# A change to a kernel

A Trainium2 kernel in Tile. Each change is traced through the code before it is run; then its result is given, and at the end why.

## The inputs

From the reference program:

~~~python
kernel_name = 'mk_recurrent_d2_jaxref_r8_d9c046'
~~~

The reference program's inputs, by name, type and shape:

~~~text
L0_attn_x: float32 [4, 1024, 128]
L0_attn_Wq: float32 [128, 128]
L0_attn_bq: float32 [128]
L0_attn_Wk: float32 [128, 128]
L0_attn_bk: float32 [128]
L0_attn_Wv: float32 [128, 128]
L0_attn_bv: float32 [128]
L0_attn_Wo: float32 [128, 128]
L0_attn_bo: float32 [128]
L0_attn_rel_table: float32 [255, 8]
L0_ffn_gate_w: float32 [128, 8]
L0_ffn_gate_b: float32 [8]
L0_ffn_expert_w: float32 [8, 128, 128]
L0_ffn_expert_b: float32 [8, 128]
L1_attn_Wq: float32 [128, 128]
L1_attn_Wk: float32 [128, 128]
L1_attn_Wv: float32 [128, 128]
L1_attn_Wo: float32 [128, 128]
L1_attn_lq1: float32 [8]
L1_attn_lk1: float32 [8]
L1_attn_lq2: float32 [8]
L1_attn_lk2: float32 [8]
L1_ffn_router_w: float32 [8, 128]
L1_ffn_w1: float32 [8, 256, 128]
L1_ffn_b1: float32 [8, 256]
L1_ffn_w2: float32 [8, 128, 256]
L1_ffn_b2: float32 [8, 128]
~~~

## The kernel

This version passes the check below. Parts that the changes do not touch are left out, as marked.

~~~python
import math
from contextlib import ExitStack
import concourse.bass as bass
import concourse.tile as tile
from concourse import mybir
from concourse._compat import with_exitstack
from concourse.masks import make_identity
# ... lines 8 to 13 stand in the diff
P = 128
NB = 4
NT = 8
S = NT * P
NH = 16
HD = 8
HG = 4
NG = NH // HG
NQ = 4
NE = 8
FF = 256
EPS = 1e-5
LAMBDA_INIT = 0.8 - 0.6 * math.exp(-0.3 * 6)
FMAX = 3.4028234663852886e38
FLOOR = -3.4028232635611926e38
MASK = -3.0e38
GW = 512
BW = 3 * P
# ... lines 32 to 37 stand in the diff
    nc = tc.nc
    keep = ctx.enter_context(tc.tile_pool(name="keep", bufs=1))
    kept = ctx.enter_context(tc.tile_pool(name="kept", bufs=1, space=bass.MemoryType.DRAM))
    x1d = [kept.tile([P, NT, P], F32, tag=f"x1d{b}", name=f"x1d{b}") for b in range(NB)]
    g1d = [kept.tile([P, NT, P], F32, tag=f"g1d{b}", name=f"g1d{b}") for b in range(NB)]
    flag = keep.tile([1, 1], I32, tag="flag", name="flag")
    with ExitStack() as inner:
# ... lines 45 to 49 left out
def both_layers(ctx, tc, a, out, x1d, g1d, flag):
    nc = tc.nc
    const = ctx.enter_context(tc.tile_pool(name="const", bufs=1))
    one = ctx.enter_context(tc.tile_pool(name="one", bufs=1))
    two = ctx.enter_context(tc.tile_pool(name="two", bufs=2))
    three = ctx.enter_context(tc.tile_pool(name="three", bufs=3))
    four = ctx.enter_context(tc.tile_pool(name="four", bufs=4))
    six = ctx.enter_context(tc.tile_pool(name="six", bufs=6))
    dram = ctx.enter_context(tc.tile_pool(name="dram", bufs=2, space=bass.MemoryType.DRAM))
    dconst = ctx.enter_context(tc.tile_pool(name="dconst", bufs=1, space=bass.MemoryType.DRAM))
    ps_t = ctx.enter_context(tc.tile_pool(name="ps_t", bufs=2, space=bass.MemoryType.PSUM))
# ... lines 61 to 63 left out
    def bank():
        return ps_m.tile([P, 512], F32, tag="bank", name="bank")
    def small(shape, tag, dtype=F32):
        return two.tile(shape, dtype, tag=tag, name=tag)
    def big(name, shape=(P, NT, P), dtype=F32):
        return four.tile(list(shape), dtype, tag="big", name=name)
    def over(t, shape):
        return t.unsqueeze(2).to_broadcast(shape)
# ... lines 72 to 75 left out
    def load(shape, tag, src, pool=None):
# ... lines 77 to 79 left out
    def transposed(dst, srcs, act=False):
        for k in range(0, len(srcs), 4):
            part = srcs[k : k + 4]
            ps = bank()
            for m, src in enumerate(part):
                nc.tensor.transpose(ps[:, m * P : (m + 1) * P], src, ident)
            (nc.scalar.copy if act else nc.vector.tensor_copy)(
                dst[:, k : k + len(part), :],
                ps[:, : len(part) * P].rearrange("p (m f) -> p m f", f=P),
            )
# ... lines 90 to 95 left out
    tables = []
    for lo, n, at in ((127, 128, 0), (0, 127, 128)):
        src = a["L0_attn_rel_table"][lo : lo + n, :]
# ... lines 99 to 102 left out
        nat = two.tile([P, 4, P], F32, tag="part", name="wnat")
# ... lines 104 to 123 left out
    nc.gpsimd.iota(
        order,
        pattern=[[1, NE]],
        base=-NE,
        channel_multiplier=0,
        allow_small_or_imprecise_dtypes=True,
    )
    def triangle(tag, pattern, channel):
        wide = one.tile([P, P], F32, tag="wide", name="wide")
        nc.gpsimd.memset(wide, 0.0)
        nc.gpsimd.affine_select(
            out=wide,
            in_=wide,
            compare_op=ALU.is_ge,
            fill=MASK,
            base=0,
            pattern=[[pattern, P]],
            channel_multiplier=channel,
        )
        t = const.tile([P, P], BF16, tag=tag, name=tag)
        nc.vector.tensor_copy(t, wide)
# ... lines 145 to 156 stand in the diff
            in_=flip,
            compare_op=ALU.not_equal,
            fill=1.0,
            base=-(P - 1),
            pattern=[[1, P]],
            channel_multiplier=1,
        )
        ps = bank()
        for n, at, nat in tables:
            rep = one.tile([n, NH, HD], F32, tag=f"relrep{at}", name="relrep")
            nc.vector.tensor_copy(rep, nat.unsqueeze(1).to_broadcast([n, NH, HD]))
            nc.tensor.matmul(
                ps[:, at : at + n],
                lhsT=rep.rearrange("p h d -> p (h d)"),
                rhs=flip[:n, P - n :],
# ... lines 172 to 177 left out
        nc.vector.tensor_tensor(bias_r, bk, rel[:, 254:255], ALU.add)
    def position_pieces():
        own = one.tile([NS, 3], F32, tag="own", name="own")
        nc.vector.tensor_reduce(
            own, ident[:NS, :NS].rearrange("p (s y d) -> p y s d", s=3, y=3), AX.XY, ALU.add
        )
        diff = one.tile([NS, 256], F32, tag="diff", name="diff")
        nc.vector.tensor_scalar(diff, rel[:NS, :], rel[:NS, 0:1], None, ALU.subtract)
        for y in range(3):
            piece = three.tile([NS, 256], BF16, tag="fpiece", name="fpiece")
            nc.vector.tensor_copy(piece, diff)
            if y < 2:
                nc.vector.tensor_tensor(diff, diff, piece, ALU.subtract)
            if y == 0:
                nc.vector.tensor_scalar(fs, piece, own[:, 0:1], None, ALU.mult)
            else:
                nc.vector.scalar_tensor_tensor(
                    fs, piece, own[:, y : y + 1], fs, ALU.mult, ALU.add
# ... lines 196 to 206 stand in the diff
        nc.sync.dma_start(
            nat[:, 0:2, :], a["L1_ffn_w1"][e].rearrange("(c p) h -> p c h", p=P)
        )
        nc.sync.dma_start(nat[:, 2:4, :], a["L1_ffn_w2"][e].rearrange("h (c f) -> h c f", f=P))
    def turn_expert(e):
        nat = raw.pop(e)
# ... lines 213 to 226 stand in the diff
            prod = small([P, HD], "lprod")
            nc.vector.tensor_tensor(prod, lv[2 * k], lv[2 * k + 1], ALU.mult)
            nc.vector.tensor_reduce(dots[:, k : k + 1], prod, AX.X, ALU.add)
        ex = one.tile([P, 2], F32, tag="lexp", name="lexp")
        nc.scalar.activation(ex, dots, AF.Exp)
        nc.vector.tensor_tensor(lam, ex[:, 0:1], ex[:, 1:2], ALU.subtract)
        nc.vector.tensor_scalar(lam, lam, LAMBDA_INIT, None, ALU.add)
    stacks = []
# ... lines 235 to 241 stand in the diff
    for m in range(2):
        t = const.tile([P, HG, GW], F32, tag=f"pos{m}", name=f"pos{m}")
        pos_tiles.append(t)
    skews = []
    for m in range(3):
        t = dconst.tile([P, HG, GW], F32, tag=f"skew{m}", name=f"skew{m}")
# ... lines 248 to 254 stand in the diff
        if clock[0] is None or n == 0:
            f()
        else:
            todo.setdefault(clock[0] + n, []).append(f)
    def constant_parts():
        row = big("row", (NR - NS, S), BF16)
        nc.vector.memset(row, 1.0)
        for pair in stacks:
            for t in pair:
                full = [NR - NS, HG, S]
                nc.scalar.dma_start(t[NS:NR], row.unsqueeze(1).to_broadcast(full))
        for t in pos_tiles:
# ... lines 267 to 272 stand in the diff
    class Sequence:
        def __init__(self, layer, b):
            self.layer, self.b, self.projected = layer, b, {}
    class Step:
        def __init__(self, q, g, t):
            self.q, self.g, self.t = q, g, t
            n = NT if q.layer == 0 else 2 * t + 2
# ... lines 280 to 283 left out
            self.pos, self.sp, self.mx = {}, {}, None
# ... lines 285 to 294 left out
    def inverse_root(r, v, n, pool=nc.gpsimd):
        pool.tensor_scalar(v, v, 1.0 / n, EPS, ALU.mult, ALU.add)
        n = v.shape[1]
        finite = one.tile([P, 64], F32, tag="finite", name="finite")[:, :n]
        pool.tensor_scalar(finite, v, FMAX, None, ALU.is_le)
        pool.tensor_scalar(v, v, FMAX, None, ALU.min)
        half = one.tile([P, 64], I32, tag="halved", name="halved")[:, :n]
        t = one.tile([P, 64], F32, tag="newton", name="newton")[:, :n]
        def guess():
            nc.vector.tensor_scalar(half, v.bitcast(I32), 1, None, ALU.logical_shift_right)
            nc.vector.tensor_scalar(
                r.bitcast(I32), half, -1.0, float(0x5F3759DF), ALU.mult, ALU.add
            )
        def refine():
            for _ in range(3):
                pool.tensor_tensor(t, r, r, ALU.mult)
                pool.tensor_tensor(t, t, v, ALU.mult)
# ... lines 312 to 319 stand in the diff
        q.xn = xn = big("xn")
        sq = big("sq")
        def centre():
            nc.vector.tensor_scalar(mean, mean, 1.0 / P, None, ALU.mult)
            nc.vector.tensor_tensor(xn, x, over(mean, full), ALU.subtract)
        nc.vector.tensor_reduce(mean, x, AX.X, ALU.add)
        after(1, centre)
# ... lines 327 to 333 stand in the diff
        half = range(4 * k, 4 * k + 4)
        transposed(q.xnT[:, 4 * k : 4 * k + 4, :], [q.xn[:, n, :] for n in half])
    def project(q, which, k):
        wt = layers[q.layer]
        flat = q.xnT.rearrange("p n t -> p (n t)")
        if k == 0:
            dsts = [big("QT" if which == 0 else "KT", (P, S))]
            if q.layer == 0 and which == 1:
                dsts.append(big("KR", (P, S)))
            q.projected[which] = dsts
        dsts = q.projected[which]
        cols = slice(k * 512, (k + 1) * 512)
        ps = bank()
        nc.tensor.matmul(ps, lhsT=wt[:, which, :], rhs=flat[:, cols], start=True, stop=True)
        if which == 0 and q.layer == 0:
            nc.vector.tensor_scalar(dsts[0][:, cols], ps, bq, HD**-0.5, ALU.add, ALU.mult)
        elif which == 0:
# ... lines 351 to 356 left out
    def values_of(q, blocks):
        wide, n = (HD + 1, NH) if q.layer == 0 else (2 * HD + 1, NH // 2)
# ... lines 359 to 363 left out
        ps = bank()
# ... lines 365 to 372 left out
        for m, k in enumerate(blocks):
            part = ps[:, m * VW : m * VW + P].rearrange("p (h d) -> p h d", h=n)
            dst = q.va[:, k, :, 1:]
            if q.layer == 0:
                bias = bv.rearrange("p (h d) -> p h d", h=n)
# ... lines 378 to 381 left out
        dst = q.lg[:, blocks[0] : blocks[-1] + 1, :]
        if q.layer == 0:
            full = [P, len(blocks), NE]
# ... lines 385 to 394 left out
    def split(q, which, engines=((nc.gpsimd.tensor_copy, nc.gpsimd),) * 2, width=S):
        if which == 0:
            q.qd = dram.tile([NH * QP * HD, S], BF16, tag="qd", name="qd")
            work = [(q.projected[0][0], q.qd, QP)]
        else:
# ... lines 400 to 403 left out
            work = [(x, d, 3) for x, d in zip(q.projected[1], q.kd)]
        slot, pace = 0, 2 - q.layer
        for (x, d, n), (copy, engine) in zip(work, engines):
            if q.layer == 1:
                after(slot, lambda x=x: sizes(q, which, x))
            view = d.rearrange("(h y d) t -> h y d t", y=n, d=HD)
            for lo in range(0, S, width):
                cols = slice(lo, lo + width)
                state = {"src": x[:, cols]}
                def piece(y, view=view[..., cols], n=n, state=state, copy=copy):
                    t = four.tile([P, S], BF16, tag="piece", name=f"piece{y}")
                    state["piece"] = t = t[:, :width]
                    copy(t, state["src"])
                    def store():
                        for at in range(y, n, 3):
                            nc.sync.dma_start(view[:, at], t)
                    after(2, store)
                def remainder(state=state, engine=engine):
                    if "rest" not in state:
                        state["rest"] = big("rest", (P, S))[:, :width]
                    engine.tensor_tensor(state["rest"], state["src"], state["piece"], ALU.subtract)
                    state["src"] = state["rest"]
                for y in range(3):
                    after(slot, lambda y=y, f=piece: f(y))
                    slot += pace
                    if y < 2:
                        after(slot, remainder)
                        slot += pace
# ... lines 432 to 438 stand in the diff
            lambda: nc.vector.tensor_tensor(at, lg, over(mx, full), ALU.is_equal),
            lambda: nc.vector.tensor_tensor(at, at, orders, ALU.mult),
            lambda: nc.vector.tensor_reduce(first, at, AX.X, ALU.min),
            lambda: nc.vector.tensor_tensor(hot, orders, over(first, full), ALU.is_equal),
        ]
        return mx, hot, work
    def route(q):
        full = [P, NT, NE]
        lg = q.lg
# ... lines 448 to 456 stand in the diff
                lambda: nc.vector.scalar_tensor_tensor(
                    rest, hot1, -FMAX, rest, ALU.mult, ALU.add
                ),
                *more,
                lambda: nc.vector.tensor_tensor(p2, m2, m1, ALU.subtract),
                lambda: nc.scalar.activation(p2, p2, AF.Exp),
# ... lines 463 to 474 stand in the diff
        ps = bank()
        for m in range(4):
            nc.tensor.transpose(ps[:NE, m * P : (m + 1) * P], q.w[:, 4 * k + m, :], ident)
        nc.vector.tensor_copy(q.wT[:, k * 512 : (k + 1) * 512], ps[:NE, :])
    def expert_bias(q, k):
        if k == 0:
            q.g = two.tile([P, NT, P], F32, tag="g", name="g")
        ps = bank()
# ... lines 483 to 494 left out
    def experts0(q, n, k):
        ps = bank()
        nc.tensor.matmul(
            ps,
            lhsT=q.xnT[:, n, :],
# ... lines 500 to 503 left out
        part = two.tile([P, 4, P], F32, tag="part", name="part")
        nc.vector.tensor_tensor(
            part,
            ps.rearrange("p (e f) -> p e f", f=P),
            over(q.w[:, n, 4 * k : 4 * k + 4], [P, 4, P]),
            ALU.mult,
        )
        def add():
            nc.gpsimd.tensor_tensor(part[:, 0:2], part[:, 0:2], part[:, 2:4], ALU.add)
# ... lines 513 to 563 stand in the diff
        after(1, lambda: nc.gpsimd.tensor_tensor(t, t, q.g, ALU.mult))
        after(2, lambda: nc.gpsimd.tensor_tensor(q.g, q.g, t, ALU.add))
        if q.layer == 1:
            after(5, lambda: nc.sync.dma_start(g1d[q.b], q.g))
    def load_keys(q, g):
        q.ks[g] = turn("ks", stacks)
        n = 0
        for t, d in zip(q.ks[g], q.kd):
            view = d.rearrange("(h r) t -> r h t", r=3 * HD)[:, g * HG : (g + 1) * HG, :]
            for s in range(3):
                after(n, lambda t=t, s=s, v=view: nc.sync.dma_start(t[24 * s : 24 * s + 24], v))
                n += 1
    def load_queries(st):
        q, g, t = st.q, st.g, st.t
        st.qs = six.tile([NR, HG, 2 * P], BF16, tag="qs", name="qs")
        view = q.qd.rearrange("(h r) t -> r h t", r=QP * HD)
        def rows(s):
# ... lines 581 to 588 left out
    def position_rows(st, m, k):
        if k == 0:
            st.pos[m] = two.tile([P, HG, BW], F32, tag="rows", name="rows")
        rows = st.pos[m]
        ps = bank()
# ... lines 594 to 606 left out
        skew = turn("skew", skews)
        st.pos[m] = (skew, rows)
# ... lines 609 to 617 left out
        skew, rows = st.pos[m]
        pos = turn("pos", pos_tiles)
        at, c0, n = (0, P, 2 * P) if i == 0 else (P, 0, 2 * P) if i == NT - 1 else (0, 0, BW)
# ... lines 621 to 634 left out
        st.pos[m] = pos
# ... lines 636 to 664 left out
    def score(ps, st, m, j, keys, lo, hi, start=True, stop=True):
# ... lines 666 to 675 left out
            st.sp[m] = four.tile([P, HG * BW + P], F32, tag="sp", name="sp")
        ps = ps_s.tile([P, 512], F32, tag="s", name="s")
# ... lines 678 to 690 left out
        ps = ps_s.tile([P, 512], F32, tag="s", name="s")
        at = 0
        for keys, run in zip(st.q.ks[st.g], runs):
# ... lines 694 to 706 left out
    def causal1(st, m, heads, lo, wide, slot, n):
        (keys,) = st.q.ks[st.g][:1]
        diagonal = lo + wide == n
        w = wide * P
        ps = ps_s.tile([P, 512], F32, tag="s", name="s")
# ... lines 712 to 714 left out
        for k, j in enumerate(heads):
            last = wide == 1 and j == heads[-1]
# ... lines 717 to 739 left out
        nc.scalar.activation(cols, cols, AF.Identity, bias=st.nm[:, m, j : j + 1])
    def split_maxima(st):
        st.m3 = four.tile([P, 2, 3, HG], BF16, tag="m3", name="m3")
        rest = four.tile([P, 2, HG], F32, tag="mrest", name="mrest")
        src = st.nm
        for y in range(3):
            nc.vector.tensor_copy(st.m3[:, :, y, :], src)
            if y < 2:
                nc.vector.tensor_tensor(rest, src, st.m3[:, :, y, :], ALU.subtract)
                src = rest
    def spread_maxima(st):
        ps = ps_s.tile([P, 512], F32, tag="s", name="turned_m")
        for m in range(2):
            nc.tensor.matmul(
                ps[: 3 * HG, m * P : (m + 1) * P],
# ... lines 755 to 759 left out
        mt = small([3 * HG, 2 * P], "mt", BF16)
        nc.vector.tensor_copy(mt, ps[: 3 * HG, : 2 * P])
        nc.sync.dma_start(st.qs[NS:NR], mt)
    def turned_scores(st, jb):
        q, t = st.q, st.t
        keys = q.ks[st.g]
        ps = ps_t.tile([P, HG, 2 * P], F32, tag="st", name="st")
        skip = P if q.layer and jb == 2 * t + 1 else 0
# ... lines 768 to 774 stand in the diff
            )
        m = jb - 2 * t
        for j in range(HG):
            if q.layer and m < 0:
                direct(j, 0, 0, 2)
            elif q.layer and j % 2 == 0:
                pair = (j, j + 1)
                for h in pair:
# ... lines 783 to 785 left out
                for h in pair:
                    direct(h, 0, m, m + 1, False, h == pair[1])
            if q.layer:
                continue
            away = [jb - 2 * t, jb - 2 * t - 1]
# ... lines 791 to 820 left out
        st.os = two.tile([P, 2 * P], F32, tag="os", name="os")
        nc.vector.tensor_copy(st.os, o_ps[:, : 2 * P])
    def finish_step(st):
# ... lines 824 to 826 left out
        ps = ps_s.tile([P, 512], F32, tag="s", name="turned")
# ... lines 828 to 831 left out
        rows = ps[:, : 2 * P].rearrange("p (m j w) -> p m j w", m=2, w=32)
# ... lines 833 to 845 left out
        both = small([P, 2, HG, 2 * HD], "both")
# ... lines 847 to 852 left out
        halves = both.rearrange("p m (h two) d -> p m h two d", two=2)
# ... lines 854 to 861 left out
        after(1, first_less_second)
    def norm_heads(q, groups, engine=nc.gpsimd):
        lo, n = groups[0] * 32, len(groups) * HG // 2
        rows = q.o[:, :, lo : lo + 16 * n].rearrange("p i (h d) -> p i h d", d=2 * HD)
        full = [P, NT, n, 2 * HD]
        sq = big("sq1")[:, :, : 16 * n].rearrange("p i (h d) -> p i h d", d=2 * HD)
        engine.tensor_tensor(sq, rows, rows, ALU.mult)
# ... lines 869 to 878 stand in the diff
            q.xr = big("xr")
            nc.sync.dma_start(q.xr, source(q))
        half = range(4 * k, 4 * k + 4)
        transposed(q.oT[:, 4 * k : 4 * k + 4, :], [q.o[:, n, :] for n in half])
    def output(q, k):
        ps = bank()
        for m in range(4):
# ... lines 886 to 892 left out
        half = slice(4 * k, 4 * k + 4)
        s = two.tile([P, 4, P], F32, tag="part", name="s_sb")
        part = ps.rearrange("p (m f) -> p m f", f=P)
        if q.layer == 0:
            nc.vector.tensor_tensor(s, part, bo.unsqueeze(1).to_broadcast([P, 4, P]), ALU.add)
        else:
            nc.vector.tensor_tensor(s, part, q.g[:, half, :], ALU.mult)
        def residual():
            engine = nc.vector if q is seqs[-1] else nc.gpsimd
            if q.layer == 0:
                engine.tensor_tensor(s, s, q.g[:, half, :], ALU.mult)
            engine.tensor_tensor(s, s, q.xr[:, half, :], ALU.add)
        def store():
            if q.layer == 0:
                nc.sync.dma_start(x1d[q.b][:, half, :], s)
            else:
                to = out[q.b, k * 512 : (k + 1) * 512, :]
                nc.sync.dma_start(to.rearrange("(n p) d -> p n d", p=P), s)
        after(1, residual)
        after(3, store)
# ... lines 913 to 919 stand in the diff
                st = Step(q, g, t)
                steps.append(st)
                begin.append(len(slots))
                slots += [(st, jb) for jb in st.blocks]
        q.last = len(slots)
    early = []
    def at(slot, f, where=None):
        slot = math.floor(slot)
        if slot < 0:
            early.append((slot, len(early), f))
        else:
            (todo if where is None else where).setdefault(slot, []).append(f)
    LEAD = {0: 5, 1: 7}
    RATE = {0: 2.0, 1: 2.0}
    due = float(len(slots))
    job_slots = []
    for n in reversed(range(len(steps))):
        st = steps[n]
# ... lines 938 to 943 left out
    for n, jobs, times in reversed(job_slots):
        st = steps[n]
        q = st.q
        first = times[0]
# ... lines 948 to 962 left out
        for m, end in ((0, times[cut - 1]), (1, times[-1])):
            at(end + 1, lambda st=st, m=m: maxima(st, m))
            if q.layer == 0:
                for j in range(HG):
                    at(end + 1 + j, lambda st=st, m=m, j=j: lower(st, m, j))
        at(times[-1] + 1, lambda st=st: split_maxima(st))
        s = math.floor(times[-1]) + 3
        at(s, lambda st=st: spread_maxima(st), urgent)
    def prepare(q):
        work = [(lambda: load_x(q), False), (lambda: layernorm(q), False)]
        work += [(lambda k=k: transpose_xn(q, k), True) for k in range(2)]
        for which in range(2):
            work += [(lambda w=which, k=k: project(q, w, k), True) for k in range(2)]
            work.append((lambda w=which: split(q, w), False))
        for blocks in (range(0, 3), range(3, 6), range(6, 8)):
            work.append((lambda blocks=blocks: values_of(q, blocks), True))
        return work
    def gates(q):
        work = [(lambda: route(q), False)]
        work += [(lambda k=k: turn_route(q, k), True) for k in range(2)]
        work += [(lambda k=k: expert_bias(q, k), True) for k in range(2)]
        if q.layer == 0:
# ... lines 985 to 996 stand in the diff
        n = sum(uses for _, uses in work)
        k = 0
        places = []
        for f, uses in work:
            s = free[min(len(free) * k // n, len(free) - 1)]
            at(s, f)
            places.append(s)
            if uses:
                taken.add(s)
                k += 1
        return places
    load_x(seqs[0])
    position_table()
    layernorm(seqs[0], nc.vector)
    first = prepare(seqs[0])
    for f, _ in first[2:6]:
        f()
    on_two = (nc.scalar.copy, nc.vector)
    split(seqs[0], 0, (on_two,), S // 2)
    for f, _ in first[7:9]:
        f()
    position_pieces()
    constant_parts()
# ... lines 1020 to 1031 stand in the diff
        elif q.layer:
# ... lines 1033 to 1039 stand in the diff
            banked = [(f, True) for f in work]
            turned, queries, keys, values = banked[2:4], work[4:7], work[7:10], banked[10:]
            queries = [(queries[0], True), (queries[1], True), (queries[2], False)]
            keys = [(keys[0], True), (keys[1], True), (keys[2], False)]
            if q.layer == 0:
# ... lines 1045 to 1061 stand in the diff
            if k == 2:
                extra.append((layer1_smalls, True))
            for s, e in zip(spread_over(q.first + 20, q.last, extra), some):
                at(s - 5, lambda e=e: load_expert(e))
    for _, _, f in sorted(early, key=lambda x: x[:2]):
        f()
    with tc.manual_schedule():
        last = None
        s = 0
        while s < len(slots) or any(k >= s for k in todo) or last:
            clock[0] = s
            ready = None
            if s < len(slots):
                st, jb = slots[s]
                ready = (st, jb, *turned_scores(st, jb))
            search = searches.get(s, [])
            half = (len(search) + 1) // 2
            for f in search[:half] + urgent.get(s, []):
                f()
            if last:
                weigh(*last)
                st, jb = last[:2]
# ... lines 1084 to 1086 left out
            last = ready
# ... lines 1088 to 1091 left out
    ps = bank()
# ... lines 1093 to 1097 left out
def guarded_layer1(ctx, tc, a, out, x1d, g1d):
    nc = tc.nc
    one = ctx.enter_context(tc.tile_pool(name="g_one", bufs=1))
    two = ctx.enter_context(tc.tile_pool(name="g_two", bufs=2))
# ... lines 1102 to 1105 left out
    def bank():
        return ps_1.tile([P, 512], F32, tag="g_bank", name="g_bank")
    def keep(shape, tag):
        return one.tile(shape, F32, tag="g_" + tag, name="g_" + tag)
    def pair(shape, tag):
        return two.tile(shape, F32, tag="g_" + tag, name="g_" + tag)
    def over(t, shape):
        return t.unsqueeze(2).to_broadcast(shape)
# ... lines 1114 to 1117 left out
    def transposed(dst, srcs):
        for k in range(0, len(srcs), 4):
            part = srcs[k : k + 4]
            ps = bank()
            for m, src in enumerate(part):
                nc.tensor.transpose(ps[:, m * P : (m + 1) * P], src, ident)
            nc.vector.tensor_copy(
                dst[:, k : k + len(part), :],
                ps[:, : len(part) * P].rearrange("p (m f) -> p m f", f=P),
            )
# ... lines 1128 to 1134 left out
        both = pair([P, 2, HD], "lv")
        for m, name in enumerate((u, v)):
            nc.sync.dma_start(both[:, m, :], a["L1_attn_" + name].partition_broadcast(P))
        prod = pair([P, HD], "lprod")
# ... lines 1139 to 1146 left out
        full = [P, NT, P]
# ... lines 1148 to 1154 left out
        xn = keep(full, "xn")
        nc.vector.tensor_tensor(xn, x, over(mean, full), ALU.subtract)
        sq = keep(full, "sq")
# ... lines 1158 to 1160 left out
        nc.scalar.activation(var, var, AF.Sqrt, bias=eps, scale=1.0 / P)
        rstd = pair([P, NT], "rstd")
        nc.vector.reciprocal(rstd, var)
        nc.vector.tensor_tensor(xn, xn, over(rstd, full), ALU.mult)
        xnT = keep(full, "xnT")
# ... lines 1166 to 1168 left out
        for m, dst in ((0, QT), (1, KT)):
# ... lines 1170 to 1266 left out
        rows = o_all.rearrange("p i h d -> p (i h) d")
        n = NT * NH // 2
        wide = [P, n, 2 * HD]
        nc.gpsimd.tensor_tensor(sq.rearrange("p i (h d) -> p (i h) d", d=2 * HD), rows, rows, ALU.mult)
        ms = pair([P, n], "ms")
# ... lines 1272 to 1274 left out
        nc.scalar.activation(ms, ms, AF.Sqrt, bias=eps, scale=1.0 / (2 * HD))
# ... lines 1276 to 1320 left out
    (shape, dtype), = _OUTS
# ... lines 1322 to 1328 left out
~~~

## The check

Each version is built for the chip and then run in the instruction-level simulator with its race detector on. The run must end, and the outputs must be finite and agree with the reference within bounds. A version can fail by a data race, a semaphore race, a deadlock, NaN or inf, wrong values, a read of memory that it has not written, or a refusal by the build. The simulator fills memory that was never written with NaN and refuses most reads of bytes that still belong to an earlier tile. Tile gives a tile its slot at its first write; tiles of one tag take their slots in the order in which the code first writes them, while other ready work may be reordered; a deadlock over slots is found when the kernel is built.

## Change 1, to the kernel above

~~~diff
--- before.py
+++ after.py
@@ -8,6 +8,7 @@
 F32 = mybir.dt.float32
 BF16 = mybir.dt.bfloat16
 I32 = mybir.dt.int32
+U32 = mybir.dt.uint32
 AF = mybir.ActivationFunctionType
 ALU = mybir.AluOpType
 AX = mybir.AxisListType
@@ -32,6 +33,9 @@
 NS = 72
 NR = 75
 VW = P + NE
+PT = 2 * NT + NE - 1
+TRASH = PT * P
+WR = 4 * P + 2
 QP = 5
 @with_exitstack
 def tile_two_layers(ctx: ExitStack, tc: tile.TileContext, a: dict, out: bass.AP):
@@ -145,12 +149,40 @@
         return t
     mask_q = triangle("mask_q", -1, 1)
     mask_k = triangle("mask_k", 1, -1)
+    onesb = const.tile([P, P], BF16, tag="onesb", name="onesb")
+    nc.gpsimd.memset(onesb, 1.0)
+    before = const.tile([P, P], BF16, tag="before", name="before")
+    up_to = const.tile([P, NE, NE], F32, tag="up_to", name="up_to")
+    nc.gpsimd.memset(up_to, 1.0)
+    tiles_at = const.tile([P, PT], F32, tag="tiles_at", name="tiles_at")
+    own_row = const.tile([P, 1], F32, tag="own_row", name="own_row")
+    for t, pattern, step in ((tiles_at, [[1, PT]], 0), (own_row, [[0, 1]], 1)):
+        nc.gpsimd.iota(
+            t,
+            pattern=pattern,
+            base=0,
+            channel_multiplier=step,
+            allow_small_or_imprecise_dtypes=True,
+        )
+    for t, src, pattern, channel, base in (
+        (before, onesb, [[1, P]], -1, -1),
+        (up_to, up_to, [[1, NE], [-1, NE]], 0, 0),
+    ):
+        nc.gpsimd.affine_select(
+            out=t,
+            in_=src,
+            compare_op=ALU.is_ge,
+            fill=0.0,
+            base=base,
+            pattern=pattern,
+            channel_multiplier=channel,
+        )
     rel = const.tile([P, 256], F32, tag="rel", name="rel")
     bias_l = const.tile([P, 1], F32, tag="bias_l", name="bias_l")
     bias_r = const.tile([P, 1], F32, tag="bias_r", name="bias_r")
     fs = const.tile([NS, 256], BF16, tag="fs", name="fs")
     def position_table():
-        flip = const.tile([P, P], F32, tag="flip", name="flip")
+        flip = one.tile([P, P], F32, tag="wide", name="flip")
         nc.gpsimd.memset(flip, 0.0)
         nc.gpsimd.affine_select(
             out=flip,
@@ -196,11 +228,9 @@
                 )
     b1n = load([2 * NE, P], "b1n", a["L1_ffn_b1"].rearrange("e (c p) -> (e c) p", p=P), one)
     rn = load([NE, P], "rn", a["L1_ffn_router_w"], one)
-    b1t = const.tile([P, 2 * NE], F32, tag="b1t", name="b1t")
     lam = const.tile([P, 1], F32, tag="lam", name="lam")
     lv = [spread(f"L1_attn_{v}", HD) for v in ("lq1", "lk1", "lq2", "lk2")]
-    w1d = dconst.tile([P, 2 * NE, P], F32, tag="w1d", name="w1d")
-    w2d = dconst.tile([P, 2 * NE, P], F32, tag="w2d", name="w2d")
+    wd = dconst.tile([NE * P, WR], F32, tag="wd", name="wd")
     raw = {}
     def load_expert(e):
         raw[e] = nat = one.tile([P, 4, P], F32, tag="wn", name="w1n")
@@ -213,14 +243,16 @@
         t = two.tile([P, 4, P], F32, tag="part", name="w1t")
         transposed(t, [nat[:, m, :] for m in range(4)])
         def store():
-            nc.sync.dma_start(w1d[:, 2 * e : 2 * e + 2, :], t[:, 0:2, :])
-            nc.sync.dma_start(w2d[:, 2 * e : 2 * e + 2, :], t[:, 2:4, :])
+            nc.sync.dma_start(wd[e * P : (e + 1) * P, : 4 * P], t.rearrange("p m f -> p (m f)"))
         after(1, store)
     def layer1_smalls():
         ps = bank()
         nc.tensor.transpose(ps[:, : 2 * NE], b1n, ident[: 2 * NE, : 2 * NE])
         nc.tensor.transpose(ps[:, 32 : 32 + NE], rn, ident[:NE, :NE])
+        b1t = one.tile([P, 2 * NE], F32, tag="b1t", name="b1t")
         nc.vector.tensor_copy(b1t, ps[:, : 2 * NE])
+        b1d = wd.rearrange("(e p) w -> p e w", p=P)[:, :, 4 * P :]
+        after(1, lambda: nc.sync.dma_start(b1d, b1t.rearrange("p (e c) -> p e c", c=2)))
         nc.vector.tensor_copy(wvs[1][:, P:], ps[:, 32 : 32 + NE])
         dots = one.tile([P, 2], F32, tag="dots", name="dots")
         for k in range(2):
@@ -235,7 +267,7 @@
     for m in range(2):
         pair = []
         for side in "lr":
-            t = const.tile([NR, HG, S], BF16, tag=f"ks{side}{m}", name=f"ks{side}{m}")
+            t = const.tile([P, HG, S], BF16, tag=f"ks{side}{m}", name=f"ks{side}{m}")
             pair.append(t)
         stacks.append(pair)
     pos_tiles = []
@@ -248,7 +280,16 @@
         skews.append(t)
     o_ps = ps_o.tile([P, 512], F32, tag="o", name="o")
     nc.vector.memset(o_ps, 0.0)
-    turns = {"ks": 0, "pos": 0, "skew": 0}
+    turns = {"ks": 0, "pos": 0, "skew": 0, "weights": 0, "picked": 0}
+    xnd = [dconst.tile([S, P], F32, tag=f"xnd{m}", name=f"xnd{m}") for m in range(2)]
+    xsd = [dconst.tile([TRASH + P, P], F32, tag=f"xsd{m}", name=f"xsd{m}") for m in range(2)]
+    ysd = [dconst.tile([TRASH + P, P], F32, tag=f"ysd{m}", name=f"ysd{m}") for m in range(2)]
+    spare = [t.rearrange("p h v -> p (h v)") for t in pos_tiles]
+    spare += [stacks[m][1].rearrange("p h t -> p (h t)").bitcast(F32) for m in range(2)]
+    weight_tiles = [t[:, m * WR : (m + 1) * WR] for m in range(3) for t in spare]
+    picked_tiles = [
+        t[:, 3 * WR + m * P : 3 * WR + (m + 1) * P] for m in range(3) for t in spare
+    ]
     todo, urgent, searches, taken = {}, {}, {}, set()
     clock = [None]
     def after(n, f):
@@ -267,6 +308,12 @@
             nc.gpsimd.memset(t[:, :, BW:], 0.0)
         for t in skews:
             nc.scalar.dma_start(t[:, :, 0:P], pos_tiles[0][:, :, BW:])
+    def zero_pairs():
+        zero = pos_tiles[0][:, 0:1, BW:].to_broadcast([P, PT + 1, P])
+        for t in xsd:
+            nc.scalar.dma_start(t.rearrange("(n p) d -> p n d", p=P), zero)
+        for t in ysd:
+            nc.scalar.dma_start(t[TRASH:], pos_tiles[0][:, 0, BW:])
     def turn(what, tiles):
         turns[what] += 1
         return tiles[(turns[what] - 1) % len(tiles)]
@@ -312,8 +359,8 @@
                 pool.tensor_scalar(t, t, -0.5, 1.5, ALU.mult, ALU.add)
                 pool.tensor_tensor(r, r, t, ALU.mult)
             pool.tensor_tensor(r, r, finite, ALU.mult)
-        after(1, guess)
-        after(2, refine)
+        after(2, guess)
+        after(3, refine)
     def layernorm(q, square=nc.gpsimd):
         x, full = q.x, [P, NT, P]
         mean, var, rstd = (small([P, NT], t) for t in ("mean", "var", "rstd"))
@@ -327,7 +374,10 @@
         after(2, lambda: square.tensor_tensor(sq, xn, xn, ALU.mult))
         after(5, lambda: nc.vector.tensor_reduce(var, sq, AX.X, ALU.add))
         after(6, lambda: inverse_root(rstd, var, P))
-        after(10, lambda: nc.vector.tensor_tensor(xn, xn, over(rstd, full), ALU.mult))
+        after(11, lambda: nc.vector.tensor_tensor(xn, xn, over(rstd, full), ALU.mult))
+        if q.layer == 1:
+            q.xnd = xnd[q.b % 2].rearrange("(n p) d -> p n d", p=P)
+            after(12, lambda: nc.sync.dma_start(q.xnd, xn))
     def transpose_xn(q, k):
         if k == 0:
             q.xnT = two.tile([P, NT, P], F32, tag="xnT", name="xnT")
@@ -432,7 +482,7 @@
     def first_max(lg, tag):
         full = [P, NT, NE]
         mx, first = small([P, NT], tag + "mx"), small([P, NT], tag + "first")
-        at, hot = small(full, tag + "at"), small(full, tag + "hot")
+        at, hot = one.tile(full, F32, tag="r_at", name="r_at"), small(full, tag + "hot")
         orders = order.unsqueeze(1).to_broadcast(full)
         work = [
             lambda: nc.vector.tensor_reduce(mx, lg, AX.X, ALU.max),
@@ -448,9 +498,9 @@
         m1, hot1, work = first_max(lg, "r1")
         q.w = hot1
         if q.layer == 1:
-            rest = small(full, "rest8")
+            rest = one.tile(full, F32, tag="rest8", name="rest8")
             m2, hot2, more = first_max(rest, "r2")
-            p1, p2 = small([P, NT], "p1"), small([P, NT], "p2")
+            q.p1, q.p2 = p1, p2 = small([P, NT], "p1"), small([P, NT], "p2")
             work += [
                 lambda: nc.vector.tensor_scalar(rest, hot1, -1.0, 1.0, ALU.mult, ALU.add),
                 lambda: nc.vector.tensor_tensor(rest, rest, lg, ALU.mult),
@@ -463,12 +513,80 @@
                 lambda: nc.vector.tensor_scalar(p1, p2, 1.0, None, ALU.add),
                 lambda: nc.vector.reciprocal(p1, p1),
                 lambda: nc.vector.tensor_tensor(p2, p2, p1, ALU.mult),
+                *pair_rows(q, hot1, hot2),
                 lambda: nc.vector.tensor_tensor(hot1, hot1, over(p1, full), ALU.mult),
                 lambda: nc.vector.tensor_tensor(hot2, hot2, over(p2, full), ALU.mult),
                 lambda: nc.vector.tensor_tensor(hot1, hot1, hot2, ALU.add),
             ]
         for n, f in enumerate(work):
-            after(n, f)
+            after(n // 2 if q.layer else n, f)
+    def pair_rows(q, hot1, hot2):
+        full = [P, NT, NE]
+        tiny = lambda shape, tag, dtype=F32: one.tile(shape, dtype, tag=tag, name=tag)
+        both = tiny([P, NT + 1, NE], "r_both", BF16)
+        count, tiles, less = tiny([P, NE], "r_n"), tiny([P, NE], "r_tiles", I32), tiny([P, NE], "r_less")
+        end, prod, row = tiny([P, NE], "r_end"), tiny(full, "r_at"), tiny(full, "rest8")
+        sums = tiny([P, NT], "r_sum")
+        where, which = tiny([P, PT, NE], "r_where", BF16), tiny([P, PT], "r_which")
+        q.rows = [small([P, NT], f"rows{m}", U32) for m in range(2)]
+        q.weight_rows = small([P, PT], "wrows", U32)
+        ahead = []
+        def counted():
+            ps = bank()
+            ahead.append(ps[:, : (NT + 1) * NE].rearrange("p (n e) -> p n e", e=NE))
+            nc.tensor.matmul(
+                ps[:, : (NT + 1) * NE],
+                lhsT=before,
+                rhs=both.rearrange("p n e -> p (n e)"),
+                start=True,
+                stop=False,
+            )
+            for n in range(NT):
+                nc.tensor.matmul(
+                    ahead[0][:, n + 1 :, :],
+                    lhsT=onesb,
+                    rhs=both[:, n : n + 1, :].to_broadcast([P, NT - n, NE]),
+                    start=False,
+                    stop=(n == NT - 1),
+                )
+            nc.vector.tensor_scalar(tiles, ahead[0][:, NT, :], P - 1.0, None, ALU.add)
+            nc.vector.tensor_copy(row, ahead[0][:, :NT, :])
+        many = [P, PT, NE]
+        work = [
+            lambda: nc.vector.memset(both[:, NT, :], 0.0),
+            lambda: nc.vector.tensor_tensor(both[:, :NT, :], hot1, hot2, ALU.add),
+            counted,
+            lambda: nc.vector.tensor_scalar(tiles, tiles, 7, None, ALU.logical_shift_right),
+            lambda: nc.vector.tensor_copy(count, tiles),
+            lambda: nc.vector.tensor_tensor(
+                prod, up_to, count.unsqueeze(1).to_broadcast(full), ALU.mult
+            ),
+            lambda: nc.vector.tensor_reduce(end, prod, AX.X, ALU.add),
+            lambda: nc.vector.tensor_scalar(less, count, -1.0, -float(PT), ALU.mult, ALU.add),
+            lambda: nc.vector.tensor_tensor(less, less, end, ALU.add),
+            lambda: nc.vector.scalar_tensor_tensor(
+                row, less.unsqueeze(1).to_broadcast(full), float(P), row, ALU.mult, ALU.add
+            ),
+        ]
+        for hot, rows in zip((hot1, hot2), q.rows):
+            work += [
+                lambda hot=hot: nc.vector.tensor_tensor(prod, hot, row, ALU.mult),
+                lambda: nc.vector.tensor_reduce(sums, prod, AX.X, ALU.add),
+                lambda rows=rows: nc.vector.tensor_scalar(
+                    rows, sums, float(TRASH), None, ALU.add
+                ),
+            ]
+        return work + [
+            lambda: nc.vector.tensor_tensor(
+                where,
+                tiles_at.unsqueeze(2).to_broadcast(many),
+                end.unsqueeze(1).to_broadcast(many),
+                ALU.is_ge,
+            ),
+            lambda: nc.vector.tensor_reduce(which, where, AX.X, ALU.add),
+            lambda: nc.vector.tensor_scalar(which, which, NE - 1.0, float(P), ALU.min, ALU.mult),
+            lambda: nc.vector.tensor_scalar(q.weight_rows, which, own_row, None, ALU.add),
+        ]
     def turn_route(q, k):
         if k == 0:
             q.wT = one.tile([NE, S], F32, tag="wT", name="wT")
@@ -513,51 +631,80 @@
             for m in range(2):
                 nc.gpsimd.tensor_tensor(q.g[:, n, :], q.g[:, n, :], part[:, m], ALU.add)
         after(1, add)
-    def expert_tables():
-        w1t = pos_tiles[0].rearrange("p h (c f) -> p (h c) f", f=P)
-        w2t = pos_tiles[1].rearrange("p h (c f) -> p (h c) f", f=P)
-        nc.sync.dma_start(w1t, w1d)
-        nc.sync.dma_start(w2t, w2d)
-        return w1t, w2t
-    def hidden(q, half, e):
-        w1t, _ = q.tables
-        ps = ps_t.tile([P, 2, 512], F32, tag="st", name="hid_ps")
-        h = four.tile([P, 2, 512], F32, tag="sp", name="hid")
-        for c in range(2):
+    def gather(dst, src, rows):
+        nc.gpsimd.indirect_dma_start(
+            out=dst,
+            out_offset=None,
+            in_=src,
+            in_offset=bass.IndirectOffsetOnAxis(ap=rows, axis=0),
+            bounds_check=src.shape[0] - 1,
+            oob_is_err=False,
+        )
+    def load_tokens(q, k):
+        q.again = one.tile([P, 4, P], F32, tag="wn", name="again")
+        nc.sync.dma_start(q.again, q.xnd[:, 4 * k : 4 * k + 4, :])
+    def sort_tokens(q, n, m):
+        to = xsd[q.b % 2]
+        nc.gpsimd.indirect_dma_start(
+            out=to,
+            out_offset=bass.IndirectOffsetOnAxis(ap=q.rows[m][:, n : n + 1], axis=0),
+            in_=q.again[:, n % 4, :],
+            in_offset=None,
+            bounds_check=to.shape[0] - 1,
+            oob_is_err=False,
+        )
+    def tiles_of(k):
+        return range(4 * k, min(4 * k + 4, PT))
+    def load_weights(q, n):
+        q.weights[n] = turn("weights", weight_tiles)
+        gather(q.weights[n], wd, q.weight_rows[:, n : n + 1])
+    def load_pairs(q, k):
+        q.pairs[k] = two.tile([P, 8, P], F32, tag="rows", name="pairs")
+        view = xsd[q.b % 2].rearrange("(n p) d -> p n d", p=P)
+        nc.sync.dma_start(q.pairs[k][:, 0:4, :], view[:, 4 * k : 4 * k + 4, :])
+    def turn_pairs(q, k):
+        t = q.pairs[k]
+        n = len(tiles_of(k))
+        transposed(t[:, 4 : 4 + n, :], [t[:, m, :] for m in range(n)])
+    def hidden(q, k):
+        x = q.pairs.pop(k)
+        ps = ps_t.tile([P, 4, 2, P], F32, tag="st", name="hid_ps")
+        q.hid[k] = h = four.tile([P, 4, 2, P], F32, tag="sp", name="hid")
+        both = [(m, n, c) for m, n in enumerate(tiles_of(k)) for c in range(2)]
+        for m, n, c in both:
             nc.tensor.matmul(
-                ps[:, c, :],
-                lhsT=w1t[:, 2 * e + c, :],
-                rhs=q.xnT[:, 4 * half : 4 * half + 4, :].rearrange("p n t -> p (n t)"),
+                ps[:, m, c, :],
+                lhsT=q.weights[n][:, c * P : (c + 1) * P],
+                rhs=x[:, 4 + m, :],
                 start=True,
                 stop=True,
             )
-        for c in range(2):
-            nc.scalar.activation(
-                h[:, c, :], ps[:, c, :], AF.Gelu, bias=b1t[:, 2 * e + c : 2 * e + c + 1]
-            )
-        q.hid[half, e] = h
-    def experts1(q, half, e):
-        _, w2t = q.tables
-        h = q.hid.pop((half, e))
+        for m, n, c in both:
+            bias = q.weights[n][:, 4 * P + c : 4 * P + c + 1]
+            nc.scalar.activation(h[:, m, c, :], ps[:, m, c, :], AF.Gelu, bias=bias)
+    def results(q, k):
+        h = q.hid.pop(k)
         ps = bank()
-        for m in range(4):
+        n = len(tiles_of(k))
+        for m, at in enumerate(tiles_of(k)):
             for c in range(2):
                 nc.tensor.matmul(
                     ps[:, m * P : (m + 1) * P],
-                    lhsT=h[:, c, m * P : (m + 1) * P],
-                    rhs=w2t[:, 2 * e + c, :],
+                    lhsT=h[:, m, c, :],
+                    rhs=q.weights[at][:, (2 + c) * P : (3 + c) * P],
                     start=(c == 0),
                     stop=(c == 1),
                 )
-        part = two.tile([P, 4, P], F32, tag="part", name="part")
-        nc.vector.tensor_tensor(
-            part,
-            ps.rearrange("p (m f) -> p m f", f=P),
-            q.w[:, 4 * half : 4 * half + 4, e : e + 1].to_broadcast([P, 4, P]),
-            ALU.mult,
-        )
-        acc = q.g[:, 4 * half : 4 * half + 4, :]
-        after(1, lambda: nc.gpsimd.tensor_tensor(acc, acc, part, ALU.add))
+        y = two.tile([P, 4, P], F32, tag="part", name="y_sb")
+        nc.vector.tensor_copy(y[:, :n, :], ps[:, : n * P].rearrange("p (m f) -> p m f", f=P))
+        view = ysd[q.b % 2].rearrange("(n p) d -> p n d", p=P)
+        after(1, lambda: nc.sync.dma_start(view[:, 4 * k : 4 * k + n, :], y[:, :n, :]))
+    def pick(q, n, m):
+        y = turn("picked", picked_tiles)
+        gather(y, ysd[q.b % 2], q.rows[m][:, n : n + 1])
+        p = (q.p1, q.p2)[m][:, n : n + 1]
+        g = q.g[:, n, :]
+        after(5, lambda: nc.vector.scalar_tensor_tensor(g, y, p, g, ALU.mult, ALU.add))
     def gate(q):
         t = big("tanh")
         nc.scalar.activation(t, q.g, AF.Tanh, scale=0.5)
@@ -768,7 +915,7 @@
         def direct(j, side, lo, hi, start=True, stop=True):
             nc.tensor.matmul(
                 ps[:, j, lo * P : hi * P],
-                lhsT=keys[side][:, j, jb * P : (jb + 1) * P],
+                lhsT=keys[side][:NR, j, jb * P : (jb + 1) * P],
                 rhs=st.qs[:, j, lo * P : hi * P],
                 start=start,
                 stop=stop,
@@ -869,10 +1016,10 @@
         ms, rms = (small([P, NT * NH // 2], t)[:, : NT * n] for t in ("ms", "rms"))
         by_head = [t.rearrange("p (i h) -> p i h", h=n) for t in (ms, rms)]
         many = by_head[1].unsqueeze(3).to_broadcast(full)
-        after(2, lambda: nc.vector.tensor_reduce(by_head[0], sq, AX.X, ALU.add))
-        after(3, lambda: inverse_root(rms, ms, 2 * HD, engine))
-        after(6, lambda: engine.tensor_scalar(rms, rms, 1.0 - LAMBDA_INIT, None, ALU.mult))
-        after(7, lambda: nc.vector.tensor_tensor(rows, rows, many, ALU.mult))
+        after(4, lambda: nc.vector.tensor_reduce(by_head[0], sq, AX.X, ALU.add))
+        after(5, lambda: inverse_root(rms, ms, 2 * HD, engine))
+        after(9, lambda: engine.tensor_scalar(rms, rms, 1.0 - LAMBDA_INIT, None, ALU.mult))
+        after(12, lambda: nc.vector.tensor_tensor(rows, rows, many, ALU.mult))
     def turn_o(q, k):
         if k == 0:
             q.oT = big("oT")
@@ -913,7 +1060,7 @@
     seqs = [Sequence(layer, b) for layer in range(2) for b in range(NB)]
     steps, begin, slots = [], [], []
     for q in seqs:
-        q.ks, q.hid = {}, {}
+        q.ks, q.hid, q.pairs, q.weights = {}, {}, {}, {}
         q.first = len(slots)
         for g in range(NG):
             for t in range(NQ):
@@ -985,12 +1132,6 @@
             work += [
                 (lambda n=n, k=k: experts0(q, n, k), True) for n in range(NT) for k in range(2)
             ]
-        else:
-            for half in range(2):
-                for e0 in range(0, NE, 4):
-                    some = range(e0, e0 + 4)
-                    work.append((lambda h=half, s=some: [hidden(q, h, e) for e in s], False))
-                    work += [(lambda h=half, e=e: experts1(q, h, e), True) for e in some]
         return work + [(lambda: gate(q), False)]
     def spread_over(lo, hi, work):
         free = [s for s in range(lo, hi) if s not in taken]
@@ -1020,12 +1161,8 @@
     split(seqs[0], 1, ((nc.gpsimd.tensor_copy, nc.gpsimd), on_two))
     for f, _ in first[10:]:
         f()
-    big_tables = []
+    zero_pairs()
     for k, q in enumerate(seqs):
-        if q.layer == 1:
-            if q.b == 0:
-                at(q.first, lambda: big_tables.append(expert_tables()))
-            at(q.first + 1, lambda q=q: setattr(q, "tables", big_tables[0]))
         if q is seqs[-1]:
             at(q.last - 16, lambda q=q: norm_heads(q, range(NG - 1)))
             at(q.last + 3, lambda q=q: norm_heads(q, [NG - 1], nc.vector))
@@ -1033,7 +1170,32 @@
             at(q.last + 3, lambda q=q: norm_heads(q, range(NG)))
         tail = [(lambda q=q, m=m: turn_o(q, m), True) for m in range(2)]
         tail += [(lambda q=q, m=m: output(q, m), True) for m in range(2)]
-        spread_over(q.last + (11 if q.layer else 9), q.last + (20 if q.layer else 28), tail)
+        spread_over(q.last + (16 if q.layer else 9), q.last + (25 if q.layer else 28), tail)
+    def sorted_experts(q):
+        first = q.first
+        for k in range(2):
+            at(first - 17 + 11 * k, lambda k=k: load_tokens(q, k))
+            for n in range(8):
+                slot = first - 14 + 11 * k + n
+                at(slot, lambda n=4 * k + n // 2, m=n % 2: sort_tokens(q, n, m))
+        for n in range(PT):
+            at(first + 4 + n + 10 * (n // 8), lambda n=n: load_weights(q, n))
+        places = []
+        for r in range(3):
+            start = first + 8 + 18 * r
+            pair = [k for k in (2 * r, 2 * r + 1)]
+            for m, k in enumerate(pair):
+                at(start + m, lambda k=k: load_pairs(q, k))
+            places += spread_over(
+                start + 4, start + 9, [(lambda k=k: turn_pairs(q, k), True) for k in pair]
+            )
+            at(start + 9, lambda pair=pair: [hidden(q, k) for k in pair])
+            spread_over(
+                start + 10, start + 17, [(lambda k=k: results(q, k), True) for k in pair]
+            )
+        for n in range(2 * NT):
+            at(first + 65 + n, lambda n=n: pick(q, n // 2, n % 2))
+        at(first + 65 + 2 * NT + 6, lambda: gate(q))
     for k, q in enumerate(seqs):
         if k + 1 < len(seqs):
             work = [f for f, _ in prepare(seqs[k + 1])]
@@ -1045,17 +1207,25 @@
                 at(q.first + 24, work[0])
                 at(q.first + 28, work[1])
                 spread_over(q.first + 43, q.first + 54, turned + keys)
+                if seqs[k + 1].layer:
+                    spread_over(q.first + 54, q.first + 66, values)
                 spread_over(q.first + 76, q.first + 84, queries)
-                spread_over(q.first + 54, q.last - 24, values)
+                if not seqs[k + 1].layer:
+                    spread_over(q.first + 54, q.last - 24, values)
             else:
-                at(q.first + 6, work[0])
-                at(q.first + 13, work[1])
-                spread_over(q.first + 25, q.last - 30, turned + keys + queries + values)
+                at(q.first, work[0])
+                at(q.first + 6, work[1])
+                spread_over(q.first + 18, q.first + 44, turned + values + keys + queries)
         work = gates(q)
-        at(q.first - (24 if q.layer else 12) if k else 2, work[0][0])
-        end = q.last - 14 if q is seqs[-1] else q.last - 4
-        spread_over(q.first + (4 if k else 8), end, work[1:-1])
-        at(end + 7, work[-1][0])
+        if q.layer:
+            at(q.first - 40, work[0][0])
+            sorted_experts(q)
+            spread_over(q.first + 1, q.first + 20, work[1:-1])
+        else:
+            at(q.first - 12 if k else 2, work[0][0])
+            end = q.last - 4
+            spread_over(q.first + (4 if k else 8), end, work[1:-1])
+            at(end + 7, work[-1][0])
         if 1 <= k < NB:
             some = range(3 * k - 3, min(3 * k, NE))
             extra = [(lambda e=e: turn_expert(e), True) for e in some]
~~~

### Trace

1. Hunks in order.
- `U32`, `PT`=23, `TRASH`=2944, `WR`=514.
- Constants `onesb`, `before`, `up_to`, `tiles_at`, `own_row`. `flip` moves to tag `wide`.
- `w1d`/`w2d` become `wd` [1024, 514], and `b1t` is stored into it.
- `ks*` tiles get 128 partitions.
- DRAM `xnd`, `xsd`, `ysd`, views `weight_tiles` and `picked_tiles`, and `zero_pairs`.
- `inverse_root`, `layernorm` and `norm_heads` get later slots. `xn` is stored.
- Router scratch moves to pool `one`, and `pair_rows` is added.
- Dense experts become scatter, grouped matmuls and gather.
- `direct` slices `:NR`. The job slots are rearranged.

2. Spare views. `pos_tiles` hold 4*512 = 2048 fp32. A right key tile holds 4*1024 bf16, which is 2048 fp32 after `bitcast(F32)`. Weights take 3*514 = 1542 columns, picks end at 1542+384 = 1926, so both fit. There are 12 of each. Does layer 1 still read these tiles? Its visible calls use `direct(j, 0, ...)` and `st.q.ks[st.g][:1]`, side 0 only, and `KR` exists only for `q.layer == 0`. The first weight load comes at first+4 of layer 1, after the last layer-0 slot.

3. Partitions 75 to 127 of the key tiles are unwritten in layer 0. `direct` reads `[:NR]`. The bodies of `score` and `causal1` are left out, so their slices cannot be seen.

4. `before`: value j - p - 1 >= 0, so it is 1 where j > p. As lhsT it gives an exclusive count over tokens. The first matmul covers 72 columns with `start=True`. Trip n=0 adds column block 0 to blocks 1..8, n=4 adds block 4 to 5..8, n=7 adds block 7 to block 8. All later writes hit columns whose bits the first one set, and nothing else enters that bank meanwhile. The Trainium skill's PSUM page states that matmuls without the first flag add where the bit is set. Block 8 starts as `memset(both[:, NT, :], 0.0)` and ends as the total. The values are 0/1 in bf16 and sum in fp32, hence exact.

5. Tile counts: (count+127) >> 7 on an I32 tile. `up_to` is 1 where e >= e', so `end` is an inclusive sum. `less` = end - count - 23. `row` = less*128 + rank. A chosen entry plus 2944 gives (end-count)*128 + rank. A token with no choice gives 2944, the trash row. The maximum number of tiles for 2048 pairs over 8 experts is 16+7 = 23, which equals `PT`. Every integer is far below 2^24.

6. `which` counts the experts with end <= tile, is capped at 7, multiplied by 128, and gets `own_row`. That indexes `wd` row e*128+p, matching `wd[e * P : (e + 1) * P, : 4 * P]`. Columns 0-255 are w1 turned, 256-511 w2 turned, and 512+c the bias, as `hidden` and `results` read. `b1d` writes [P, 8, 2] there in layer 0, when k == 2. All of `wd` is written before first+4 of sequence 4.

7. Shared tags in `route`: does a bufs=1 tag stall? `r_at` is first written by the first search, then the second, then `prod`; each previous tile's last reader (`tensor_reduce(first, at...)`) comes earlier in the list. `rest8`: `row` is first written in `counted`, after `more` has finished with `rest`. The layer-1 list has 41 entries, so it ends 20 slots after first-40. `q.rows` are ready at about first-23, before the first scatter at first-14. Both row tiles are computed before the multiplications by p1 and p2.

8. Lifetimes across sequences. A layer-1 sequence has 4*(2+4+6+8) = 80 slots. `p1`, `p2` and `rows` are read no later than first+85; the second buffer goes to the next sequence, at first+40 and later; the third set starts at first+120. `r1hot` as `q.w` is read to first+20.

9. `inverse_root` uses bufs=1 tags `finite`, `halved`, `newton`, now held over slots s..s+3. Can two calls interleave, with the second `finite` written before the first `refine`? The previous sequence's `norm_heads` starts at F+3, its call at F+8, and refine at F+11. The next layernorm starts at F+6 and its call falls at F+12. They are adjacent but disjoint. The last sequence has calls at last-11 and last+8, with no overlap. Scaling at +9 follows refine at +8; `rows` is multiplied at F+15, and `turn_o` begins at F+16.

10. Weight rotation. Loads fall at F+4..11, F+22..29 and F+40..46. Tile 12 reuses view 0 at F+26; round 0 results lie in F+18..24. Tile 16 reuses view 4 at F+40, long free. Tile 20 reuses view 8 at F+44; round 1 results lie in F+36..42. Round 2 hidden is at F+53, with results in F+54..60. Picks are at F+65..80, each consumed five slots later, with six of 12 live. The gate at F+87 follows F+85.

11. Tag `part` has two buffers. In a middle sequence the outputs fall at F+20 and F+22, and results at about F+21. At F+22 the second `s_sb` wants a slot while `s_sb` 0 waits for its store at F+23 and `y_sb` for its store queued later in F+22. Is that a cycle? The `y_sb` store is a sync-queue DMA whose data is the finished vector copy, so its data does not wait on the blocked vector write. Nothing printed ties it back; the effect of `manual_schedule` cannot be seen beyond that. A small risk stays.

12. Tag `big` with four buffers around F+7..F+25: x ends at F+7, sq1 at F+7, tanh at F+9, sq at F+11. Then xn, oT and xr make three. KT comes at about F+32. This never exceeds four. `wn`: expert loads end in layer 0, and `again` is loaded at F-17 and F-6 around scatters F-14..-7 and F-3..+4.

13. DRAM contents. `zero_pairs` fills all 24 tiles of `xsd` and the trash of `ysd`. `load_pairs(5)` reads tiles 20..23, in range. Padding rows later hold finite old data whose results are never picked. `results` writes tiles 0..22, so each picked row is written. Scatter, load, store and gather all name whole DRAM tiles or views of them, whose accesses are tracked. Real tokens have distinct rows, so the skill's DMA rule about repeated scatter indices is met.

14. Operands. The indirect DMAs go from gpsimd, offsets are U32 [P,1], and PSUM is read only by vector and scalar. `hid_ps` is [P,4,2,128], two banks, each matmul inside one. Pairs use 1024 of the tag's 1536 columns. Const growth is a few hundred bytes, against three router tags of two buffers each that become two tags of one buffer. The full total cannot be formed.

15. Weighing. No fault was followed to its end. The riskiest new access is the weights gather into layer 0's key and position tiles; for the key tiles, `(keys,) = st.q.ks[st.g][:1]` and side 0 in `direct` close it. The remaining doubts are tag `part` and the unseen slices. The forecast is a pass.

Verdict before the run: it passes the check (chance of passing: 77 in 100).

### Result

The version passed the check. It also gave the right result on a Trainium2 chip.

## Why change 1 passed

A near version read memory that it had not written, or went out of bounds:

~~~text
RuntimeError: Attempt to read data for sbuf tensor rows0_15269 (id: 1539) accessed memory that's uninitialized
~~~

From that version to this one (the hunks that bear on the fault; 7 others are left out):

~~~diff
--- before.py
+++ after.py
@@ -520,5 +520,5 @@
             ]
         for n, f in enumerate(work):
-            after(n, f)
+            after(n // 2 if q.layer else n, f)
     def pair_rows(q, hot1, hot2):
         full = [P, NT, NE]
@@ -1172,11 +1171,11 @@
         tail = [(lambda q=q, m=m: turn_o(q, m), True) for m in range(2)]
         tail += [(lambda q=q, m=m: output(q, m), True) for m in range(2)]
-        spread_over(q.last + (11 if q.layer else 9), q.last + (20 if q.layer else 28), tail)
+        spread_over(q.last + (16 if q.layer else 9), q.last + (25 if q.layer else 28), tail)
     def sorted_experts(q):
         first = q.first
         for k in range(2):
-            at(first - 14 + 8 * k, lambda k=k: load_tokens(q, k))
+            at(first - 17 + 11 * k, lambda k=k: load_tokens(q, k))
             for n in range(8):
-                slot = first - 11 + 8 * k + n
+                slot = first - 14 + 11 * k + n
                 at(slot, lambda n=4 * k + n // 2, m=n % 2: sort_tokens(q, n, m))
         for n in range(PT):
~~~

The easiest place to break is the gap between `route` and the first scatter. Layer 1's `work` list has 41 entries. Counting from 0, `rows[0]` is written by entry 30 and `rows[1]` by entry 33. `route` starts at `q.first - 40`.

In the near version `after(n, f)` gave one entry per slot, so `rows0` was first written at first-10 and `rows1` at first-7. The first `sort_tokens`, for n=0 and m=0, stood at `first - 11`. The scatter was therefore written in the code before any write of its offset tile, and the message names exactly `rows0` as uninitialized. The scatter for m=1 at first-10 also preceded its write at first-7; the run stopped earlier.

The passing line `after(n // 2 if q.layer else n, f)` puts the writes at first-25 and first-24. That leaves ten slots even before the scatter that was moved earlier, to `first - 14`. The deciding rule comes from the code and the message: dependencies follow the order in which accesses are issued, so a read issued before the first write has no writer to wait for. `weight_rows`, entry 37, is written at first-22, ahead of its first gather at first+4.

The trace in hindsight. The forecast was right. Step 7 decided it: it counted the 41 entries and set the row tiles against the first scatter at first-14. Its "ready at about first-23" is false: entries 30 and 33 halve to 15 and 16, which gives first-25 and first-24. The conclusion holds. The pass settles two open doubts for the check, the `part` slots of step 11 and the unprinted key slices of step 3. The chip run also gave the right result. Step 3 rested on left-out lines, and step 11 partly on the unseen effect of `manual_schedule`.

To carry over. When slot offsets schedule a producer chain and its consumers separately, number the chain's entries and compare the slot of the entry that writes each tile with the slot of its first reader.
